# Rescheduling of the Q phase: second-sequence weight merge split in two, last Q transposes moved to other PSUM banks, first FFN operands prepared earlier

A Trainium2 kernel in raw Bass for eight cores, reviewed for correctness before it was run.

## The reference

~~~python
import numpy as np
import jax
import jax.numpy as jnp
def _softmax(x, axis=-1):
    return jax.nn.softmax(x, axis=axis)
def _gelu(x):
    return jax.nn.gelu(x, approximate=True)
def _silu(x):
    return jax.nn.silu(x)
def _sigmoid(x):
    return jax.nn.sigmoid(x)
def _layernorm(x, axis=-1, eps=1e-5):
    m = jnp.mean(x, axis=axis, keepdims=True)
    v = jnp.var(x, axis=axis, keepdims=True)
    return (x - m) / jnp.sqrt(v + eps)
def _scatter_add(tgt, idx, src, axis=0):
    return tgt.at[idx].add(src)
def _segment_sum(src, seg, n):
    return jax.ops.segment_sum(src, seg, n)
kernel_name = 'mk_seq_postln_d1_jaxref_1024_168f1f'
def setup_inputs(seed: int = 0):
    np.random.seed(seed)
    _w = jnp.asarray
    def _L0_attn_setup():
        import jax, jax.numpy as jnp
        import numpy as np
        EMBED_DIM = 1024
        NUM_HEADS = 16
        HEAD_DIM = EMBED_DIM // NUM_HEADS
        def _kernel_exp(x):
            return jnp.exp(x - jnp.max(x, axis=-1, keepdims=True))
        key = jax.random.key(seed)
        ks = jax.random.split(key, 9)
        s = 1.0 / np.sqrt(EMBED_DIM)
        inp = {'x': jax.random.normal(ks[0], (4, 8192, EMBED_DIM), dtype=jnp.float32)}
        for i, name in enumerate(['q', 'k', 'v', 'o']):
            inp[f'W{name}'] = jax.random.uniform(ks[1 + 2 * i], (EMBED_DIM, EMBED_DIM), jnp.float32, -s, s)
            inp[f'b{name}'] = jax.random.uniform(ks[2 + 2 * i], (EMBED_DIM,), jnp.float32, -s, s)
        return inp
    _L0_attn_in = _L0_attn_setup()
    def _L0_ffn_setup():
        import jax, jax.numpy as jnp
        import numpy as np
        EPS = 1e-05
        def _quantize(W):
            gamma = jnp.mean(jnp.abs(W))
            return jnp.clip(jnp.round(W / (gamma + EPS)), -1.0, 1.0)
        key = jax.random.key(seed)
        k_x, k_w1, k_b1, k_w2, k_b2 = jax.random.split(key, 5)
        n_embd = 1024
        d_ff = 4 * n_embd
        B, S = (4, 4096)
        bound1 = 1.0 / np.sqrt(n_embd)
        bound2 = 1.0 / np.sqrt(d_ff)
        x = jax.random.normal(k_x, (B, S, n_embd), dtype=jnp.float32)
        W1 = jax.random.uniform(k_w1, (d_ff, n_embd), jnp.float32, -bound1, bound1)
        b1 = jax.random.uniform(k_b1, (d_ff,), jnp.float32, -bound1, bound1)
        W2 = jax.random.uniform(k_w2, (n_embd, d_ff), jnp.float32, -bound2, bound2)
        b2 = jax.random.uniform(k_b2, (n_embd,), jnp.float32, -bound2, bound2)
        return {'x': x, 'W1': W1, 'b1': b1, 'W2': W2, 'b2': b2}
    _L0_ffn_in = _L0_ffn_setup()
    _d = {
        "L0_attn_x": _L0_attn_in["x"],
        "L0_attn_Wq": _L0_attn_in["Wq"],
        "L0_attn_bq": _L0_attn_in["bq"],
        "L0_attn_Wk": _L0_attn_in["Wk"],
        "L0_attn_bk": _L0_attn_in["bk"],
        "L0_attn_Wv": _L0_attn_in["Wv"],
        "L0_attn_bv": _L0_attn_in["bv"],
        "L0_attn_Wo": _L0_attn_in["Wo"],
        "L0_attn_bo": _L0_attn_in["bo"],
        "L0_ffn_W1": _L0_ffn_in["W1"],
        "L0_ffn_b1": _L0_ffn_in["b1"],
        "L0_ffn_W2": _L0_ffn_in["W2"],
        "L0_ffn_b2": _L0_ffn_in["b2"],
    }
    _x0 = _d["L0_attn_x"]
    _d["L0_attn_x"] = jax.random.normal(jax.random.fold_in(jax.random.key(seed), 1), (16, 2048, 1024), dtype=_x0.dtype)
    del _x0
    return _d
def reference(L0_attn_x, L0_attn_Wq, L0_attn_bq, L0_attn_Wk, L0_attn_bk, L0_attn_Wv, L0_attn_bv, L0_attn_Wo, L0_attn_bo, L0_ffn_W1, L0_ffn_b1, L0_ffn_W2, L0_ffn_b2):
    def _L0_attn_ref(x, Wq, bq, Wk, bk, Wv, bv, Wo, bo):
        import jax, jax.numpy as jnp
        import numpy as np
        EMBED_DIM = 1024
        NUM_HEADS = 16
        HEAD_DIM = EMBED_DIM // NUM_HEADS
        def _kernel_exp(x):
            return jnp.exp(x - jnp.max(x, axis=-1, keepdims=True))
        b, s, e = x.shape
        def proj(W, bias):
            return (x @ W.T + bias).reshape(b, s, NUM_HEADS, HEAD_DIM).transpose(0, 2, 1, 3)
        q = proj(Wq, bq)
        k = proj(Wk, bk)
        v = proj(Wv, bv)
        q_kern = _kernel_exp(q)
        k_kern = _kernel_exp(k)
        kv = jnp.einsum('bhsd,bhse->bhde', k_kern, v)
        k_sum = jnp.sum(k_kern, axis=2)
        denom = jnp.einsum('bhqd,bhd->bhq', q_kern, k_sum) + 1e-06
        y = jnp.einsum('bhqd,bhde->bhqe', q_kern, kv) / denom[..., None]
        y = y.transpose(0, 2, 1, 3).reshape(b, s, e)
        return y @ Wo.T + bo
    def _L0_ffn_ref(x, W1, b1, W2, b2):
        import jax, jax.numpy as jnp
        import numpy as np
        EPS = 1e-05
        def _quantize(W):
            gamma = jnp.mean(jnp.abs(W))
            return jnp.clip(jnp.round(W / (gamma + EPS)), -1.0, 1.0)
        Wq1 = _quantize(W1)
        Wq2 = _quantize(W2)
        h = jax.nn.relu(jnp.einsum('bsd,fd->bsf', x, Wq1) + b1)
        out = jnp.einsum('bsf,df->bsd', h, Wq2) + b2
        return out
    x = L0_attn_x
    x = _layernorm(x + _L0_attn_ref(x, L0_attn_Wq, L0_attn_bq, L0_attn_Wk, L0_attn_bk, L0_attn_Wv, L0_attn_bv, L0_attn_Wo, L0_attn_bo), axis=-1)
    x = _layernorm(x + _L0_ffn_ref(x, L0_ffn_W1, L0_ffn_b1, L0_ffn_W2, L0_ffn_b2), axis=-1)
    return x
~~~

## The kernel before

This version passed the check below.

Parts that the change does not touch are left out, as marked.

~~~python
import numpy as np
import concourse.bass as bass
import concourse.mybir as mybir
from concourse.bass_utils import run_bass_kernel_spmd
from concourse.alu_op_type import AluOpType
F32 = mybir.dt.float32
BF16 = mybir.dt.bfloat16
F16 = mybir.dt.float16
F8 = mybir.dt.float8e4
AF = mybir.ActivationFunctionType
AX = mybir.AxisListType
OP = AluOpType
NCORES = 8
NSEQ = 2
S = 2048
D = 1024
H = 16
HD = 64
NP = 8
F4 = 4096
F4C = 32
NT = 16
NTT = NSEQ * NT
NG = 8
NJ = 16
NPAIR = NG * NJ
NS = 8
NU = 16
EPS_LN = 1e-5
EPS_Q = 1e-5
EPS_DEN = 1e-6
# ... lines 32 to 34 left out
H_LIN = 1100.0
H_FULL = 2.0 ** 20
NSLAB = 64
AT_COM = 0
AT_W = 1376
AT_WV = AT_W + 57344
AT_X = AT_WV + 57344
AT_KV = AT_X + 31744
AT_RA = AT_KV + 8256
AT_B1 = 66976
AT_RB = AT_B1 + 65536
SB_END = 212864
# ... lines 47 to 52 left out
NQOP = 8 * NJ
NM = 16
# ... lines 55 to 87 left out
def build_program():
    nc = bass.Bass("TRN2", target_bir_lowering=False)
    xfm = nc.dram_tensor("xfm", [NSEQ, NP, 128, S], F32, kind="ExternalInput").ap()
    xtm = nc.dram_tensor("xtm", [NSEQ, NT, 128, D], F32, kind="ExternalInput").ap()
    wqT = nc.dram_tensor("wqT", [NP, 128, D], F32, kind="ExternalInput").ap()
    wkT = nc.dram_tensor("wkT", [NP, 128, D], F32, kind="ExternalInput").ap()
    wvT = nc.dram_tensor("wvT", [NP, 128, D], F32, kind="ExternalInput").ap()
    woT = nc.dram_tensor("woT", [NP, 128, D], F32, kind="ExternalInput").ap()
    w1r = nc.dram_tensor("w1r", [F4C, 128, NP, 128], F32, kind="ExternalInput").ap()
    w2r = nc.dram_tensor("w2r", [F4C, 128, D], F32, kind="ExternalInput").ap()
    bqd = nc.dram_tensor("bqd", [D], F32, kind="ExternalInput").ap()
    bkd = nc.dram_tensor("bkd", [D], F32, kind="ExternalInput").ap()
    bvd = nc.dram_tensor("bvd", [D], F32, kind="ExternalInput").ap()
    bod = nc.dram_tensor("bod", [D], F32, kind="ExternalInput").ap()
    b1d = nc.dram_tensor("b1d", [128, F4C], F32, kind="ExternalInput").ap()
    b2d = nc.dram_tensor("b2d", [D], F32, kind="ExternalInput").ap()
    out = nc.dram_tensor("out", [NSEQ, NT, 128, D], F32, kind="ExternalOutput").ap()
    w1t = nc.dram_tensor("w1t", [NJ, 128, 7, 512], F8, kind="Internal").ap()
    w2t = nc.dram_tensor("w2t", [7, 128, NJ, 512], F8, kind="Internal").ap()
    x1td = nc.dram_tensor("x1td", [NG, 128, NP, 512], F32, kind="Internal").ap()
    wqd = nc.dram_tensor("wqd", [7, 128, 2, 4, 512], BF16, kind="Internal").ap()
    wod = nc.dram_tensor("wod", [NP, 128, 2, D], BF16, kind="Internal").ap()
    x1bd = nc.dram_tensor("x1bd", [NTT, 128, D], F32, kind="Internal").ap()
    hd = nc.dram_tensor("hd", [NG, 4, 2, 128, NJ, 128], F32, kind="Internal").ap()
    ksum_hbm = nc.dram_tensor("ksum_hbm", [NSEQ, D], F32, kind="Internal").ap()
    gam_hbm = nc.dram_tensor("gam_hbm", [3, 1], F32, kind="Internal").ap()
    def stack(at, end, specs):
        got, open_ = {}, []
        if at:
            g = nc.sbuf_tensor(f"pad{at}_{specs[0][0]}", [128, at // 4], F32)
# ... lines 118 to 120 left out
        for name, shape, dt in specs:
            g = nc.sbuf_tensor(name, shape, dt)
# ... lines 123 to 256 left out
    def ps(name):
        g = nc.psum_tensor(name, [128, 512], F32)
# ... lines 259 to 261 left out
    PB = [ps(f"p{i}") for i in range(8)]
    p0, p1, p2, p3, p4, p5, p6, p7 = PB
    mbank = (p4, p5, p6, p7)
    def mk(name):
        g = nc.semaphore(name)
# ... lines 267 to 293 left out
    v_gfin, v_bmx, v_thr, v_qlt, v_qt = mk("v_gfin"), mk("v_bmx"), mk("v_thr"), mk("v_qlt"), mk("v_qt")
    v_ke, v_ve, v_qe = mk("v_ke"), mk("v_ve"), mk("v_qe")
    v_km, v_qm, v_kva, v_kvb, v_ksr = (mk(f"v_{n}") for n in ("km", "qm", "kva", "kvb", "ksr"))
    v_kvt, v_ml, v_qd, v_qn, v_qTl = (mk(f"v_{n}") for n in ("kvt", "ml", "qd", "qn", "qTl"))
    v_o, v_ln1, v_db1, v_xt, v_xo, v_v2 = mk("v_o"), mk("v_ln1"), mk("v_db1"), mk("v_xt"), mk("v_xo"), mk("v_v2")
    v_f = mk("v_f")
    v_hs, v_hl, v_u, v_ln2 = mk("v_hs"), mk("v_hl"), mk("v_u"), mk("v_ln2")
# ... lines 301 to 312 left out
        kind, k = uses[b][n - 1]
        return {"wq": (v_qwl, 7 * (k + 1)), "wo": (v_wol, k + 1), "q": (v_qt, k + 1)}[kind]
    def n_sum(p, j):
        return 2 * j + p + 1 if p < 2 else 8 + 4 * (p - 2) + j + 1
    def n_half(p, i):
        return 2 * i + p + 1 if p < 2 else 14 + 7 * (p - 2) + i + 1
    X_NEED = (1, 3, 3, 4, 5, 6, 7)
    def token_tile(n, r):
        return 2 * n + 1 - r
    def tiles(u):
        g, s = divmod(u, 2)
        return 4 * g + s, 4 * g + 2 + s
    def sync_program(e):
        def load_x(w):
            si, i = divmod(w % NM, NS)
            if w >= 2:
                e.wait_ge(t_x, 7 * (w - 1))
            for buf, sem, t in ((xa, d_xa, 2 * i), (xb, d_xb, 2 * i + 1)):
                e.dma_start(out=buf[w % 2][:], in_=xfm[si, :, :, t * 128:(t + 1) * 128].rearrange("c p t -> p c t")
# ... lines 332 to 340 left out
        def load_wq(i):
            e.wait_ge(t_k, 7 * (NM - 1) + i + 1)
            e.dma_start(out=wqT_[:, i, :, :, :], in_=wqd[i, :, :, :, :]).then_inc(d_wkq[i], 16)
        def load_wo(si, prs):
            for pr in prs:
                if si == 0 and pr >= 6:
# ... lines 347 to 366 left out
        def load_xt(n, r):
            if n:
                e.wait_ge(v_o, 2 * (2 * (n - 1) + r) + 2)
            t = token_tile(n, r)
            e.dma_start(out=xt[r][:], in_=xtm[t // NT, t % NT, :, :]).then_inc(d_xt[r], 16)
# ... lines 372 to 376 left out
        def load_w1(j):
            e.dma_start(out=w1s[:, j, :, :, :].rearrange("p o c f -> p o (c f)"),
                        in_=w1t[j, :, :, :]).then_inc(d_w1[j // 4], 16)
        def load_quarters(g):
            for b in range(2):
                e.wait_ge(d_x1t[b], 16 * (2 * g + 2))
# ... lines 383 to 465 left out
        for b in range(2):
            e.wait_ge(d_w1t[b], 16 * NJ // 2)
        load_wo(0, range(6))
        load_xt(0, 0)
        load_xt(0, 1)
        for n in range(NM):
            if n + 2 < NM:
                load_x(NM + n + 2)
            if n == 1:
                load_wo(0, range(6, NP))
            if n == NS + 1:
                load_wo(1, range(4, NP))
            if n:
                load_xt(n, 0)
                load_xt(n, 1)
            if n == NS - 1:
                load_ksrep(1)
            if n == 4:
                load_wo(1, range(4))
        load_quarters(0)
        e.wait_ge(t_qtr, 4 * NM)
        for j in range(4):
            load_w1(j)
        e.wait_ge(t_o, 2 * NM)
        for j in range(4, 8):
            load_w1(j)
        for P in range(NPAIR):
            g, j = divmod(P, NJ)
            if j == 0 and g + 1 < NG:
                load_quarters(g + 1)
            if P == 0:
                for k in range(8, NJ):
# ... lines 498 to 550 left out
    def tensor_program(e):
# ... lines 552 to 562 left out
        def k_product(m, i):
# ... lines 564 to 574 left out
            elif i == 6:
                e.wait_ge(v_ke, 6 * m + 3)
            product(m, i, wkT_, PB[B1_BANK[i]], i in (4, 6), 0 if m == 0 else None).then_inc(t_k, 1)
        def v_product(m, i):
            if i == 0 and m:
# ... lines 580 to 593 left out
            elif i == 6:
                e.wait_ge(v_ve, 5 * m + 3)
            product(m, i, wvT_, PB[4 + B1_BANK[i]], i in (4, 6), 2 if m == 0 else None).then_inc(t_x, 1)
        def q_product(n, i):
            if n == 0:
# ... lines 599 to 602 left out
            if i == 0:
                e.wait_ge(v_ke, 6 * NM) if n == 0 else e.wait_ge(v_qe, 6 * (n - 1) + 4)
            elif i == 1 and n:
                e.wait_ge(v_qe, 6 * (n - 1) + 5)
            elif i == 3 and n:
                e.wait_ge(v_qe, 6 * n)
            elif i == 4:
                e.wait_ge(s_qs1, n + 1)
            elif i == 5:
                e.wait_ge(v_qe, 6 * n + 1)
            elif i == 6:
                e.wait_ge(v_qe, 6 * n + 3)
            product(NM + n, i, wqT_, PB[B1_BANK[i]], i in (4, 6)).then_inc(t_x, 1)
        def kv(m):
            e.wait_ge(s_kexp, 2 * m + 2)
            e.wait_ge(v_ve, 5 * m + 5)
            e.wait_ge(s_v11, m + 1)
            for r in range(2):
                for pr in range(8):
                    off = (pr % 3) * 129
                    last = e.matmul(PB[4 + pr // 3][:, off:off + 129], kk[r][:, pr * 128:(pr + 1) * 128],
                                    vp[r][:, pr * 129:(pr + 1) * 129], start=(r == 0 and pr % 3 == 0),
                                    stop=(r == 1 and (pr % 3 == 2 or pr == 7)))
            last.then_inc(t_kv, 1)
        def k_sums(si):
            e.wait_ge(v_kva, 24 * (si + 1))
# ... lines 629 to 632 left out
            e.transpose(p7[0:8, 0:128], kvacc[si][:].rearrange("p (a b) -> p a b", b=129)[:, :, 128],
                        ident[:]).then_inc(t_kst, 1)
        def kv_transposed(si, banks):
            e.wait_ge(g_kvz, 16 * (si + 1))
            if si == 0:
                e.wait_ge(v_kva, 3 * NM)
                e.wait_ge(v_ksr, 2)
            else:
                e.wait_ge(v_qe, 12)
            for rr in range(2):
                for k in range(4):
                    pr = 4 * rr + k
                    last = e.transpose(banks[rr][:, k * 128:(k + 1) * 128],
                                       kvacc[si][:, pr * 129:pr * 129 + 128], ident[:])
                last.then_inc(t_kvt, 1)
        def merged(si):
            e.wait_ge(v_kvt, 2 * si + 2)
            if si:
                e.wait_ge(s_x1T, 4 * NS)
            for k in range(16):
                pr, hf = divmod(k, 2)
                n = 16 * si + k
                if k >= 4:
                    e.wait_ge(v_ml, n - 3)
                if k == 0:
                    e.wait_ge(d_wo6, 16 * (10 if si else 6))
                if hf == 0 and si == 0 and pr >= 6:
                    e.wait_ge(d_wo[pr % 2], 16)
                if hf == 0 and si == 1 and pr >= 4:
                    e.wait_ge(d_wvq[pr - 4], 48)
                bank = mbank[k % 4]
                cols = slice(hf * 512, hf * 512 + 512)
                e.matmul(bank[:, :], kvTh[:, pr, :], wo_at(si, pr)[:, 0, cols], start=True, stop=False)
                e.matmul(bank[:, :], kvTh[:, pr, :], wo_at(si, pr)[:, 1, cols], start=False, stop=False)
                e.matmul(bank[:, :], kvTl[:, pr, :], wo_at(si, pr)[:, 0, cols], start=False, stop=True).then_inc(t_m, 1)
        def q_transposed(n, r):
            e.wait_ge(v_qn, 2 * n + r + 1)
            if n == 0:
                e.wait_ge(v_ml, 16)
            else:
                e.wait_ge(v_o, 4 * (n - 1) + 2 * r + 2)
            for rr in range(2):
                for k in range(4):
                    c = 4 * rr + k
                    last = e.transpose(PB[4 + 2 * r + rr][:, k * 128:(k + 1) * 128],
                                       qs[r][:, c * 128:(c + 1) * 128], ident[:])
                last.then_inc(t_qtr, 1)
        def o_proj(n, r):
            si = n // NS
            e.wait_ge(v_qTl, 4 * n + 2 * r + 2)
            if 1 <= n <= NM - 2:
                e.wait_ge(s_x1T, 4 * (n - 1) + 2 * r + 2)
            pa, pb, qh, ql = PB[4 + 2 * r], PB[5 + 2 * r], qTh[r], qTl[r]
            for c in range(NP):
                if n % NS == 0 and c in (0, NP - 1):
                    e.wait_ge(v_ml, 16 * si + (14 if c == 0 and r == 0 else 16))
                if n == 0 and r == 0 and c == 5:
                    q_transposed(0, 1)
                sp = c == NP - 1
                e.matmul(pa[:, :], qh[:, c, :], mh[:, c, 0:512], start=(c == 0), stop=False)
                e.matmul(pb[:, :], qh[:, c, :], mh[:, c, 512:1024], start=(c == 0), stop=False)
                e.matmul(pa[:, :], qh[:, c, :], ml[:, c, 0:512], start=False, stop=False)
                e.matmul(pb[:, :], qh[:, c, :], ml[:, c, 512:1024], start=False, stop=False)
                e.matmul(pa[:, :], ql[:, c, :], mh[:, c, 0:512], start=False, stop=sp)
                last = e.matmul(pb[:, :], ql[:, c, :], mh[:, c, 512:1024], start=False, stop=sp)
            last.then_inc(t_o, 1)
        def x1_transposed(n, r, banks):
            e.wait_ge(s_ln1, 6 * (2 * n + r + 1))
            if n < NM - 2:
                e.wait_ge(v_qTl, 4 * (n + 1) + 2 * r + 2)
            elif n == NM - 2:
                e.wait_ge(v_qe, 6 * NM)
            for rr in range(2):
                for k in range(4):
                    c = 4 * rr + k
                    last = e.transpose(banks[rr][:, k * 128:(k + 1) * 128],
                                       x1[r][:, c * 128:(c + 1) * 128], ident[:])
                last.then_inc(t_x1, 1)
        def ffn1(P):
            g, j = divmod(P, NJ)
            banks = PB[4 * (P % 2):4 * (P % 2) + 4]
            for i in range(7):
                bank = banks[B1_BANK[i]]
                if i == 0:
                    if g == 0 and j % 4 == 0:
                        e.wait_ge(d_w1[j // 4], 64)
                    if P == 0:
                        e.wait_ge(v_qe, 6 * NM)
                        e.wait_ge(s_x1T, 4 * (NM - 2) + 2)
                    elif P == 1:
                        e.wait_ge(v_o, 4 * NM)
                    else:
                        e.wait_ge(s_h11, P - 1)
                elif i == 1 and P >= 2:
                    e.wait_ge(v_f, 5 * (P - 2) + 4)
                elif i == 2:
                    if P == 0:
                        e.wait_ge(s_x1T, 4 * (NM - 1))
                    elif P in (2, 4):
                        e.wait_ge(s_x1T, 4 * (NM - 1) + P - 1)
                    elif P >= 3:
                        e.wait_ge(v_f, 5 * (P - 2) + 2)
                elif i == 3:
                    if P in (2, 4):
                        e.wait_ge(s_x1T, 4 * (NM - 1) + P)
                    elif P >= 3:
                        e.wait_ge(v_f, 5 * (P - 2) + 5)
# ... lines 740 to 748 left out
                for c in range(4):
                    e.matmul(bank[:, 0:256], w1s[:, j, i, c, :], boph[g % 2][:, i, c, :],
                             start=(not adds and c == 0), stop=False, skip_group_check=adds)
                    last = e.matmul(bank[:, 0:256], w1s[:, j, i, c, :], bopl[g % 2][:, i, c, :],
                                    start=False, stop=(c == 3), skip_group_check=adds)
                last.then_inc(t_p, 1)
        def ffn2(u):
            banks = PB[4 * (u % 2):4 * (u % 2) + 4]
            ops = ((fA11, lA11, 1), (fS2, lS2, 3), (fS3, lS3, 3), (fS1, lS1, 4),
                   (fA22[u % 2], lA22, 5), (fA12, lA12, 6), (fS4, lS4, 7))
            for i in range(7):
# ... lines 760 to 792 left out
                for c in range(NJ):
                    e.matmul(bank[:, :], hi[:, c, :], w2op(i)[:, c, :], start=(not adds and c == 0), stop=False, skip_group_check=adds)
                    last = e.matmul(bank[:, :], lo[:, c, :], w2op(i)[:, c, :], start=False, stop=(c == NJ - 1), skip_group_check=adds)
                last.then_inc(t_u, 1)
        for m in range(NM):
            for i in range(7):
# ... lines 799 to 812 left out
        for n in range(NM):
            for i in range(7):
                q_product(n, i)
                if i == 2:
                    if n == 0:
                        kv(NM - 1)
                    elif n >= 2:
                        q_transposed(n - 1, 0)
                        q_transposed(n - 1, 1)
                elif i == 4:
                    if n == 0:
                        k_sums(1)
                    elif n >= 2:
                        x1_transposed(n - 2, 0, (p4, p5))
                elif i == 5:
                    if n == 1:
                        kv_transposed(0, (p6, p7))
                    elif n >= 2:
                        x1_transposed(n - 2, 1, (p6, p7))
            if n == 1:
                merged(0)
                q_transposed(0, 0)
                kv_transposed(1, (p2, p3))
            if n == NS + 1:
                merged(1)
            if n:
                o_proj(n - 1, 0)
                o_proj(n - 1, 1)
        x1_transposed(NM - 2, 0, (p0, p1))
        q_transposed(NM - 1, 0)
        q_transposed(NM - 1, 1)
        o_proj(NM - 1, 0)
        x1_transposed(NM - 2, 1, (p2, p3))
        o_proj(NM - 1, 1)
        for P in range(NPAIR):
            if P in (2, 4):
                e.wait_ge(v_f, 5 * (P - 2) + 5)
                x1_transposed(NM - 1, P // 2 - 1, (p2, p3))
            ffn1(P)
        for u in range(NU):
            ffn2(u)
    def scalar_program(e):
        def w_hi(p, i):
# ... lines 856 to 867 left out
            c = 2 * (p % 2)
            e.activation((wkT_, wvT_)[p // 2][:, i, 0, c:c + 2, :], t[n][:], AF.Identity).then_inc(s_wh, 1)
        def wq_hi(c, i):
            n = 7 * c + i
# ... lines 872 to 879 left out
            src = (wsl[0][:, 0:512], wt2[:], wsl[0][:, 512:1024], wt1[:], wsl[1][:, 0:512], wt2[:],
                   wsl[1][:, 512:1024])[i]
            e.activation(wring[:, n % 4, 0, :], src, AF.Identity).then_inc(s_qwh, 1)
        def wo_hi(k):
            b = k % 2
# ... lines 885 to 890 left out
            e.activation(wring[:, 2 * b, :, :].rearrange("p a b -> p (a b)"), wsl[b][:],
                         AF.Identity).then_inc(s_woh, 1)
        def gamma_slab(g):
            e.wait_ge(d_gsl[g % 2], 16 * (g // 2 + 1))
# ... lines 895 to 902 left out
            for g in gams(m, slot):
                gamma_slab(g)
        def kv_hi(si):
            e.wait_ge(t_m, 16) if si else None
            banks = (p2, p3) if si else (p6, p7)
            for rr in range(2):
                e.wait_ge(t_kvt, 2 * si + rr + 1)
                e.activation(kvTh[:, 4 * rr:4 * rr + 4, :].rearrange("p a b -> p (a b)"), banks[rr][:, :],
                             AF.Identity).then_inc(s_kvt, 1)
        def m_hi(si):
            if si:
                e.wait_ge(t_o, 2 * NS)
            for k in range(16):
                pr, hf = divmod(k, 2)
                e.wait_ge(t_m, 16 * si + k + 1)
                e.activation(mh[:, pr, hf * 512:hf * 512 + 512], mbank[k % 4][:, :], AF.Identity).then_inc(s_mh, 1)
        def k_exp(m, r):
            e.wait_ge(v_km, 3 * (2 * m + r) + 3)
            e.activation(kk[r][:], kk[r][:], AF.Exp).then_inc(s_kexp, 1)
        def k_start(m):
            e.wait_ge(t_k, 7 * m + 1)
            if m:
                e.wait_ge(v_ke, 6 * m)
            e.activation(u2k[:], p0[:, :], AF.Identity).then_inc(s_ks1, 1)
        def v_start(m):
            e.wait_ge(t_x, 7 * m + 1)
            if m:
                e.wait_ge(v_ve, 5 * m)
            e.activation(u2v[:], p4[:, :], AF.Identity).then_inc(s_vs1, 1)
        def v_c11(m):
            e.wait_ge(t_x, 7 * m + 5)
            if m:
                e.wait_ge(t_kv, m)
            e.activation(vp[1][:].rearrange("p (a b) -> p a b", b=129)[:, 0:4, 0:128],
                         p4[:, :].rearrange("p (a b) -> p a b", b=128), AF.Identity).then_inc(s_v11, 1)
        def q_start(n):
            e.wait_ge(t_x, 7 * (NM + n) + 1)
            if n:
                e.wait_ge(v_qe, 6 * n)
            else:
                e.wait_ge(t_kv, NM)
            e.activation(u2q[:], p0[:, :], AF.Identity).then_inc(s_qs1, 1)
        def q_exp(n, r):
            e.wait_ge(v_qm, 3 * (2 * n + r) + 3)
            e.activation(qs[r][:], qs[r][:], AF.Exp).then_inc(s_qexp, 1)
        def q_hi(n, r):
            for rr in range(2):
                e.wait_ge(t_qtr, 4 * n + 2 * r + rr + 1)
                if n:
                    e.wait_ge(t_o, 2 * (n - 1) + r + 1)
                e.activation(qTh[r][:, 4 * rr:4 * rr + 4, :].rearrange("p a b -> p (a b)"),
                             PB[4 + 2 * r + rr][:, :], AF.Identity).then_inc(s_qTh, 1)
        def x1_turned(n, r):
            if n < NM - 2:
                banks = PB[4 + 2 * r:6 + 2 * r]
            elif n == NM - 2:
                banks = PB[2 * r:2 * r + 2]
            else:
                banks = (p2, p3)
            for rr in range(2):
                e.wait_ge(t_x1, 4 * n + 2 * r + rr + 1)
                if n:
                    e.wait_ge(d_x1t[r], 16 * n)
                e.activation(x1T[r][:, 4 * rr:4 * rr + 4, :].rearrange("p a b -> p (a b)"), banks[rr][:, :],
                             AF.Identity).then_inc(s_x1T, 1)
        def ln1_sum(n, b):
            k = 2 * n + b
            e.wait_ge(v_o, 2 * k + 2)
            e.activation(junk[:], x1[b][:], AF.Identity, accum_out=lnt[:, b:b + 1]).then_inc(s_ln1, 1)
        def ln1_rest(n, b):
            k = 2 * n + b
# ... lines 974 to 980 left out
            e.wait_ge(s_ln1, 6 * k + 4)
            e.activation(lnt[:, 12 + b:13 + b], lnt[:, 2 + b:3 + b], AF.Identity,
                         scale=lnt[:, 10 + b:11 + b]).then_inc(s_ln1, 1)
            e.wait_ge(s_ln1, 6 * k + 5)
            e.activation(x1[b][:], x1[b][:], AF.Identity, bias=lnt[:, 12 + b:13 + b],
                         scale=lnt[:, 10 + b:11 + b]).then_inc(s_ln1, 1)
        def x_operand_hi(g, i):
            src = (xq[0], tT2, tT3, tT1, xq[2], tN4, xq[3])[i]
            if i == 0:
# ... lines 990 to 996 left out
            else:
                e.wait_ge(v_xt, 4 * g + (0, 2, 3, 1, 0, 4, 0)[i])
            e.activation(boph[g % 2][:, i, :, :], src[:], AF.Identity).then_inc(s_xo, 1)
        def f1_start(P):
            b = P % 2
# ... lines 1002 to 1022 left out
        def ln2_sums(u):
            b = u % 2
            e.wait_ge(v_u, 9 * u + 7)
            e.activation(junk2[:], rb[b][:], AF.Identity, accum_out=lnt2[:, 1:2]).then_inc(s_ln2, 1)
            e.wait_ge(v_u, 9 * u + 9)
            e.wait_ge(s_ln2, 8 * u + 1)
            e.activation(junk2[:], ra[b][:], AF.Identity, accum_out=lnt2[:, 0:1]).then_inc(s_ln2, 1)
        def ln2_rest(u):
            b = u % 2
# ... lines 1032 to 1041 left out
            e.wait_ge(v_ln2, 4 * u + 4)
            e.activation(rb[b][:], rb[b][:], AF.Identity, bias=lnt2[:, 13:14], scale=lnt2[:, 11:12]).then_inc(s_ln2, 1)
            e.activation(ra[b][:], ra[b][:], AF.Identity, bias=lnt2[:, 12:13], scale=lnt2[:, 10:11]).then_inc(s_ln2, 1)
        for i in range(3):
            w_hi(0, i)
# ... lines 1047 to 1070 left out
            k_exp(m, 1)
            side(m, 4)
            side(m, 5)
            side(m, 6)
            v_c11(m)
            side(m, 7)
        for n in range(NM):
            if n >= 2:
                ln1_sum(n - 2, 1)
            q_start(n)
            if n >= 2:
                ln1_rest(n - 2, 1)
            if n == 1:
                kv_hi(0)
                m_hi(0)
                q_hi(0, 0)
                kv_hi(1)
                q_hi(0, 1)
            elif n:
                q_hi(n - 1, 0)
                q_hi(n - 1, 1)
            if n >= 2:
                x1_turned(n - 2, 0)
                x1_turned(n - 2, 1)
            if n == NS + 1:
                m_hi(1)
            q_exp(n, 0)
            q_exp(n, 1)
            if n:
                ln1_sum(n - 1, 0)
                ln1_rest(n - 1, 0)
        x1_turned(NM - 2, 0)
        q_hi(NM - 1, 0)
        q_hi(NM - 1, 1)
        ln1_sum(NM - 2, 1)
        ln1_rest(NM - 2, 1)
        for i in range(4):
            x_operand_hi(0, i)
        x1_turned(NM - 2, 1)
        ln1_sum(NM - 1, 0)
        ln1_rest(NM - 1, 0)
        for i in range(4, 7):
            x_operand_hi(0, i)
        for P in range(NPAIR):
            g, j = divmod(P, NJ)
            if P in (2, 4):
                x1_turned(NM - 1, P // 2 - 1)
            f1_start(P)
            if P == 0:
                ln1_sum(NM - 1, 1)
            elif P == 1:
                ln1_rest(NM - 1, 1)
            late = 3 if g == 0 else 0
            if g + 1 < NG and j - late in (2, 4, 6, 7, 8, 9, 10):
                x_operand_hi(g + 1, (2, 4, 6, 7, 8, 9, 10).index(j - late))
            f1_rest(P)
        for u in range(NU):
# ... lines 1128 to 1131 left out
            if u >= 2:
                e.wait_ge(v_u, 9 * (u - 2) + 1)
            e.activation(s1u[b][:], PB[4 * b][:, :], AF.Identity).then_inc(s_us1, 1)
            if u:
                ln2_rest(u - 1)
        s, v, c = 8 * (NU - 1), 4 * (NU - 1), 9 * (NU - 1)
        e.wait_ge(v_u, c + 7)
        e.activation(junk2[:], rb[1][:], AF.Identity, accum_out=lnt2[:, 1:2]).then_inc(s_ln2, 1)
        e.wait_ge(v_ln2, v + 2)
        e.activation(junk2[:], rb[1][:], AF.Square, scale=LN2_SQ, bias=lnt2[:, 5:6],
# ... lines 1142 to 1146 left out
        e.wait_ge(v_ln2, v + 4)
        e.activation(rb[1][:], rb[1][:], AF.Identity, bias=lnt2[:, 13:14], scale=lnt2[:, 11:12]).then_inc(s_ln2, 1)
        e.wait_ge(v_u, c + 8)
        e.activation(junk2[:, 0:512], ra[1][:, 0:512], AF.Identity, accum_out=lnt2[:, 0:1]).then_inc(s_ln2, 1)
        e.wait_ge(v_ln2, v + 6)
        e.activation(junk2[:, 0:512], ra[1][:, 0:512], AF.Square, scale=LN2_SQ, bias=lnt2[:, 4:5],
                     accum_out=lnt2[:, 6:7]).then_inc(s_ln2, 1)
        e.wait_ge(v_u, c + 9)
        e.activation(junk2[:, 512:1024], ra[1][:, 512:1024], AF.Identity, accum_out=lnt2[:, 1:2]).then_inc(s_ln2, 1)
        e.wait_ge(s_ln2, s + 8)
        e.activation(junk2[:, 512:1024], ra[1][:, 512:1024], AF.Square, scale=LN2_SQ, bias=lnt2[:, 4:5],
# ... lines 1158 to 1167 left out
    def vector_program(e):
# ... lines 1169 to 1459 left out
            e.tensor_copy(ksrow[:, :], p7[0:8, 0:128]).then_inc(v_ksr, 1)
        def kv_lo(si):
            banks = (p2, p3) if si else (p6, p7)
            for rr in range(2):
                e.wait_ge(s_kvt, 2 * si + rr + 1)
                e.scalar_tensor_tensor(kvTl[:, 4 * rr:4 * rr + 4, :].rearrange("p a b -> p (a b)"),
                                       banks[rr][:, :], 1.0,
                                       kvTh[:, 4 * rr:4 * rr + 4, :].rearrange("p a b -> p (a b)"),
                                       op0=OP.mult, op1=OP.subtract).then_inc(v_kvt, 1)
        def m_lo(si):
            for k in range(16):
                pr, hf = divmod(k, 2)
                cols = slice(hf * 512, hf * 512 + 512)
                e.wait_ge(s_mh, 16 * si + k + 1)
                e.scalar_tensor_tensor(ml[:, pr, cols], mbank[k % 4][:, :], 1.0, mh[:, pr, cols],
                                       op0=OP.mult, op1=OP.subtract).then_inc(v_ml, 1)
        def q_u2(n):
            e.wait_ge(t_x, 7 * (NM + n) + 2)
            e.wait_ge(s_qs1, n + 1)
            add(u2q[:], p1[:, :], u2q[:]).then_inc(v_qe, 1)
        def q_u3(n):
            e.wait_ge(t_x, 7 * (NM + n) + 3)
            e.wait_ge(v_qe, 6 * n + 1)
            add(u3q[:], p2[:, :], u2q[:]).then_inc(v_qe, 1)
        def q_c22(n):
            e.wait_ge(t_x, 7 * (NM + n) + 4)
            e.wait_ge(v_qe, 6 * n + 2)
            add(qb[0][:, 512:1024], p3[:, :], u3q[:]).then_inc(v_qe, 1)
        def q_c11(n):
            e.wait_ge(t_x, 7 * (NM + n) + 5)
            if n == 0:
                e.wait_ge(d_bkvq, 48)
            add(qb[1][:, 0:512], p0[:, :], bq_r[:, 0:512]).then_inc(v_qe, 1)
        def q_c21(n):
            e.wait_ge(t_x, 7 * (NM + n) + 6)
            add(qb[0][:, 0:512], p1[:, :], u3q[:]).then_inc(v_qe, 1)
        def q_c12(n):
            e.wait_ge(t_x, 7 * (NM + n) + 7)
            add(qb[1][:, 512:1024], p3[:, :], u2q[:]).then_inc(v_qe, 1)
        def q_bias(n, r):
            e.wait_ge(v_qe, 6 * n + (6 if r else 5))
            cols = slice(512 * r, 1024)
            e.tensor_tensor(qb[r][:, cols], qb[r][:, cols], bq_r[:, cols], op=OP.add).then_inc(v_qm, 1)
# ... lines 1503 to 1522 left out
            e.wait_ge(v_qd, 4 * k + 3)
            e.reciprocal(den[r][:], den[r][:]).then_inc(v_qd, 1)
            e.wait_ge(v_qd, 4 * k + 4)
            e.tensor_tensor(heads(qs[r]), heads(qs[r]), one(den[r]).broadcast_to([128, H, HD]),
                            op=OP.mult).then_inc(v_qn, 1)
        def q_lo(n, r):
            for rr in range(2):
                e.wait_ge(s_qTh, 4 * n + 2 * r + rr + 1)
                e.scalar_tensor_tensor(qTl[r][:, 4 * rr:4 * rr + 4, :].rearrange("p a b -> p (a b)"),
                                       PB[4 + 2 * r + rr][:, :], 1.0,
                                       qTh[r][:, 4 * rr:4 * rr + 4, :].rearrange("p a b -> p (a b)"),
                                       op0=OP.mult, op1=OP.subtract).then_inc(v_qTl, 1)
        def o_out(n, r):
            e.wait_ge(t_o, 2 * n + r + 1)
            e.wait_ge(g_xt, 2 * n + r + 1)
            if n:
                e.wait_ge(t_x1, 4 * (n - 1) + 2 * r + 2)
                e.wait_ge(d_x1b[r], 16 * n)
            for hf in range(2):
                cols = slice(512 * hf, 512 * hf + 512)
                add(x1[r][:, cols], PB[4 + 2 * r + hf][:, :], xt[r][:, cols]).then_inc(v_o, 1)
        def ln1_mean(n, r):
            k = 2 * n + r
            e.wait_ge(s_ln1, 6 * k + 1)
            e.tensor_scalar(lnt[:, 2 + r:3 + r], lnt[:, r:r + 1], -1.0 / D, None, op0=OP.mult).then_inc(v_ln1, 1)
            e.tensor_scalar(lnt[:, 4 + r:5 + r], lnt[:, r:r + 1], -(D ** -1.5), None, op0=OP.mult).then_inc(v_ln1, 1)
        def x_operand(g, k):
            if k in (0, 1, 3, 6):
                if k == 0:
# ... lines 1552 to 1833 left out
        v_c12(NM - 1)
        x_late(NM)
        for n in range(NM):
            w = NM + n + 1
            more = n + 1 < NM
            if n >= 2:
                o_out(n - 2, 1)
            if more:
                x_lo(w, 0)
            if n >= 2:
                ln1_mean(n - 2, 1)
            q_u2(n)
            if n == 1:
                q_norm(0, 0)
            q_u3(n)
            if more:
                x_sum(w, 3)
                x_lo(w, 2)
            if n == 0:
# ... lines 1853 to 1855 left out
            elif n >= 2:
                q_lo(n - 1, 0)
            q_c22(n)
            if n >= 2:
                q_lo(n - 1, 1)
            elif n == 0:
                ks_row(1)
# ... lines 1863 to 1867 left out
                x_lo(w, 3)
            q_c21(n)
            if n == 1:
                kv_lo(0)
            if n != 1:
                q_bias(n, 0)
                q_max(n, 0)
            q_c12(n)
            if n == 1:
                m_lo(0)
                q_lo(0, 0)
                q_norm(0, 1)
                kv_lo(1)
                q_lo(0, 1)
                q_bias(n, 0)
                q_max(n, 0)
            elif n == NS + 1:
                m_lo(1)
            q_bias(n, 1)
            q_max(n, 1)
            if more:
                x_lo(w, 4)
                x_lo(w, 5)
            if n:
                q_norm(n, 0)
            if more:
                x_sum(w, 4)
                x_lo(w, 6)
            if n:
                q_norm(n, 1)
            if n:
                o_out(n - 1, 0)
                ln1_mean(n - 1, 0)
        o_out(NM - 2, 1)
        q_lo(NM - 1, 0)
        q_lo(NM - 1, 1)
        ln1_mean(NM - 2, 1)
        for k in range(6):
            x_operand(0, k)
        o_out(NM - 1, 0)
        ln1_mean(NM - 1, 0)
        for k in range(6, 11):
            x_operand(0, k)
        o_out(NM - 1, 1)
        for P in range(NPAIR):
            g, j = divmod(P, NJ)
            f1_out(P)
            if P == 0:
                ln1_mean(NM - 1, 1)
            late = 3 if g == 0 else 0
            if g + 1 < NG and 2 <= j - late <= 12:
                x_operand(g + 1, j - late - 2)
            for k in w2steps[P]:
                quant_w2(k)
# ... lines 1922 to 1970 left out
    def gpsimd_program(e):
# ... lines 1972 to 2006 left out
        def store_x1T(n, r):
            t = token_tile(n, r)
            e.wait_ge(s_x1T, 4 * n + 2 * r + 2)
            e.dma_start(out=x1td[t // 4, :, :, 128 * (t % 4):128 * (t % 4) + 128], in_=x1T[r][:]).then_inc(d_x1t[r], 16)
        def add_b2(u):
# ... lines 2012 to 2078 left out
        for u in range(NU):
            ta, tb = tiles(u)
            b = u % 2
            last = u == NU - 1
            e.wait_ge(s_ln2, 8 * u + (5 if last else 7))
            e.dma_start(out=out[tb // NT, tb % NT, :, :], in_=rb[b][:]).then_inc(d_ob[b], 16)
            e.wait_ge(s_ln2, 8 * u + (12 if last else 8))
            cols = slice(0, 512 if last else D)
            e.dma_start(out=out[ta // NT, ta % NT, :, cols], in_=ra[b][:, cols]).then_inc(d_oa[b], 16)
# ... lines 2088 to 2161 left out
~~~

## The change

The change removes idle time on the tensor engine in two places. The merge of the second sequence's KV with Wo is split: its first eight blocks run right after the last output projection of sequence 0, and the other eight stay one trip later. At the end of the Q phase, the last tile's Q transposes go to banks p0 to p3 inside `o_proj(NM - 2, 1)`. The first FFN quarters are loaded earlier, so that vector and scalar can start on the FFN operands while the last projections run.

~~~diff
--- before.py
+++ after.py
@@ -318,8 +318,10 @@
         return 2 * i + p + 1 if p < 2 else 14 + 7 * (p - 2) + i + 1
     X_NEED = (1, 3, 3, 4, 5, 6, 7)
     def token_tile(n, r):
         return 2 * n + 1 - r
+    def q_banks(n, r):
+        return PB[2 * r:2 * r + 2] if n == NM - 1 else PB[4 + 2 * r:6 + 2 * r]
     def tiles(u):
         g, s = divmod(u, 2)
         return 4 * g + s, 4 * g + 2 + s
     def sync_program(e):
@@ -472,18 +474,19 @@
             if n + 2 < NM:
                 load_x(NM + n + 2)
             if n == 1:
                 load_wo(0, range(6, NP))
-            if n == NS + 1:
-                load_wo(1, range(4, NP))
+            if n == NM - 1:
+                load_quarters(0)
             if n:
                 load_xt(n, 0)
                 load_xt(n, 1)
+            if n == NS:
+                load_wo(1, range(4, NP))
             if n == NS - 1:
                 load_ksrep(1)
             if n == 4:
                 load_wo(1, range(4))
-        load_quarters(0)
         e.wait_ge(t_qtr, 4 * NM)
         for j in range(4):
             load_w1(j)
         e.wait_ge(t_o, 2 * NM)
@@ -644,15 +647,17 @@
                     pr = 4 * rr + k
                     last = e.transpose(banks[rr][:, k * 128:(k + 1) * 128],
                                        kvacc[si][:, pr * 129:pr * 129 + 128], ident[:])
                 last.then_inc(t_kvt, 1)
-        def merged(si):
+        def merged(si, ks):
             e.wait_ge(v_kvt, 2 * si + 2)
-            if si:
-                e.wait_ge(s_x1T, 4 * NS)
-            for k in range(16):
+            for k in ks:
                 pr, hf = divmod(k, 2)
                 n = 16 * si + k
+                if si and k in (0, 2):
+                    e.wait_ge(v_o, 4 * (NS - 1) + k + 2)
+                elif si and k == 8:
+                    e.wait_ge(s_x1T, 4 * NS)
                 if k >= 4:
                     e.wait_ge(v_ml, n - 3)
                 if k == 0:
                     e.wait_ge(d_wo6, 16 * (10 if si else 6))
@@ -668,27 +673,37 @@
         def q_transposed(n, r):
             e.wait_ge(v_qn, 2 * n + r + 1)
             if n == 0:
                 e.wait_ge(v_ml, 16)
+            elif n == NS:
+                e.wait_ge(v_ml, 24)
+            elif n == NM - 1:
+                e.wait_ge(v_qe, 6 * NM)
             else:
                 e.wait_ge(v_o, 4 * (n - 1) + 2 * r + 2)
+            banks = q_banks(n, r)
             for rr in range(2):
                 for k in range(4):
                     c = 4 * rr + k
-                    last = e.transpose(PB[4 + 2 * r + rr][:, k * 128:(k + 1) * 128],
+                    last = e.transpose(banks[rr][:, k * 128:(k + 1) * 128],
                                        qs[r][:, c * 128:(c + 1) * 128], ident[:])
                 last.then_inc(t_qtr, 1)
         def o_proj(n, r):
             si = n // NS
             e.wait_ge(v_qTl, 4 * n + 2 * r + 2)
             if 1 <= n <= NM - 2:
                 e.wait_ge(s_x1T, 4 * (n - 1) + 2 * r + 2)
+            elif n == NM - 1:
+                e.wait_ge(v_o, 4 * (n - 1) + 2 * r + 2)
             pa, pb, qh, ql = PB[4 + 2 * r], PB[5 + 2 * r], qTh[r], qTl[r]
             for c in range(NP):
                 if n % NS == 0 and c in (0, NP - 1):
                     e.wait_ge(v_ml, 16 * si + (14 if c == 0 and r == 0 else 16))
                 if n == 0 and r == 0 and c == 5:
                     q_transposed(0, 1)
+                if n == NM - 2 and r == 1 and c == 5:
+                    q_transposed(NM - 1, 0)
+                    q_transposed(NM - 1, 1)
                 sp = c == NP - 1
                 e.matmul(pa[:, :], qh[:, c, :], mh[:, c, 0:512], start=(c == 0), stop=False)
                 e.matmul(pb[:, :], qh[:, c, :], mh[:, c, 512:1024], start=(c == 0), stop=False)
                 e.matmul(pa[:, :], qh[:, c, :], ml[:, c, 0:512], start=False, stop=False)
@@ -697,12 +712,10 @@
                 last = e.matmul(pb[:, :], ql[:, c, :], mh[:, c, 512:1024], start=False, stop=sp)
             last.then_inc(t_o, 1)
         def x1_transposed(n, r, banks):
             e.wait_ge(s_ln1, 6 * (2 * n + r + 1))
-            if n < NM - 2:
+            if n < NM - 1:
                 e.wait_ge(v_qTl, 4 * (n + 1) + 2 * r + 2)
-            elif n == NM - 2:
-                e.wait_ge(v_qe, 6 * NM)
             for rr in range(2):
                 for k in range(4):
                     c = 4 * rr + k
                     last = e.transpose(banks[rr][:, k * 128:(k + 1) * 128],
@@ -829,20 +842,20 @@
                         kv_transposed(0, (p6, p7))
                     elif n >= 2:
                         x1_transposed(n - 2, 1, (p6, p7))
             if n == 1:
-                merged(0)
+                merged(0, range(16))
                 q_transposed(0, 0)
                 kv_transposed(1, (p2, p3))
             if n == NS + 1:
-                merged(1)
+                merged(1, range(8, 16))
             if n:
                 o_proj(n - 1, 0)
                 o_proj(n - 1, 1)
+            if n == NS:
+                merged(1, range(8))
+        o_proj(NM - 1, 0)
         x1_transposed(NM - 2, 0, (p0, p1))
-        q_transposed(NM - 1, 0)
-        q_transposed(NM - 1, 1)
-        o_proj(NM - 1, 0)
         x1_transposed(NM - 2, 1, (p2, p3))
         o_proj(NM - 1, 1)
         for P in range(NPAIR):
             if P in (2, 4):
@@ -908,12 +921,12 @@
             for rr in range(2):
                 e.wait_ge(t_kvt, 2 * si + rr + 1)
                 e.activation(kvTh[:, 4 * rr:4 * rr + 4, :].rearrange("p a b -> p (a b)"), banks[rr][:, :],
                              AF.Identity).then_inc(s_kvt, 1)
-        def m_hi(si):
+        def m_hi(si, ks):
             if si:
                 e.wait_ge(t_o, 2 * NS)
-            for k in range(16):
+            for k in ks:
                 pr, hf = divmod(k, 2)
                 e.wait_ge(t_m, 16 * si + k + 1)
                 e.activation(mh[:, pr, hf * 512:hf * 512 + 512], mbank[k % 4][:, :], AF.Identity).then_inc(s_mh, 1)
         def k_exp(m, r):
@@ -950,9 +963,9 @@
                 e.wait_ge(t_qtr, 4 * n + 2 * r + rr + 1)
                 if n:
                     e.wait_ge(t_o, 2 * (n - 1) + r + 1)
                 e.activation(qTh[r][:, 4 * rr:4 * rr + 4, :].rearrange("p a b -> p (a b)"),
-                             PB[4 + 2 * r + rr][:, :], AF.Identity).then_inc(s_qTh, 1)
+                             q_banks(n, r)[rr][:, :], AF.Identity).then_inc(s_qTh, 1)
         def x1_turned(n, r):
             if n < NM - 2:
                 banks = PB[4 + 2 * r:6 + 2 * r]
             elif n == NM - 2:
@@ -1076,14 +1089,16 @@
             side(m, 7)
         for n in range(NM):
             if n >= 2:
                 ln1_sum(n - 2, 1)
+            if n == NS + 1:
+                m_hi(1, range(8))
             q_start(n)
             if n >= 2:
                 ln1_rest(n - 2, 1)
             if n == 1:
                 kv_hi(0)
-                m_hi(0)
+                m_hi(0, range(16))
                 q_hi(0, 0)
                 kv_hi(1)
                 q_hi(0, 1)
             elif n:
@@ -1092,26 +1107,27 @@
             if n >= 2:
                 x1_turned(n - 2, 0)
                 x1_turned(n - 2, 1)
             if n == NS + 1:
-                m_hi(1)
+                m_hi(1, range(8, 16))
             q_exp(n, 0)
             q_exp(n, 1)
             if n:
                 ln1_sum(n - 1, 0)
+                if n == NM - 1:
+                    x_operand_hi(0, 0)
                 ln1_rest(n - 1, 0)
-        x1_turned(NM - 2, 0)
         q_hi(NM - 1, 0)
         q_hi(NM - 1, 1)
+        x_operand_hi(0, 1)
         ln1_sum(NM - 2, 1)
         ln1_rest(NM - 2, 1)
-        for i in range(4):
+        for i in range(2, 7):
             x_operand_hi(0, i)
-        x1_turned(NM - 2, 1)
+        x1_turned(NM - 2, 0)
         ln1_sum(NM - 1, 0)
         ln1_rest(NM - 1, 0)
-        for i in range(4, 7):
-            x_operand_hi(0, i)
+        x1_turned(NM - 2, 1)
         for P in range(NPAIR):
             g, j = divmod(P, NJ)
             if P in (2, 4):
                 x1_turned(NM - 1, P // 2 - 1)
@@ -1465,10 +1481,10 @@
                 e.scalar_tensor_tensor(kvTl[:, 4 * rr:4 * rr + 4, :].rearrange("p a b -> p (a b)"),
                                        banks[rr][:, :], 1.0,
                                        kvTh[:, 4 * rr:4 * rr + 4, :].rearrange("p a b -> p (a b)"),
                                        op0=OP.mult, op1=OP.subtract).then_inc(v_kvt, 1)
-        def m_lo(si):
-            for k in range(16):
+        def m_lo(si, ks):
+            for k in ks:
                 pr, hf = divmod(k, 2)
                 cols = slice(hf * 512, hf * 512 + 512)
                 e.wait_ge(s_mh, 16 * si + k + 1)
                 e.scalar_tensor_tensor(ml[:, pr, cols], mbank[k % 4][:, :], 1.0, mh[:, pr, cols],
@@ -1528,9 +1544,9 @@
         def q_lo(n, r):
             for rr in range(2):
                 e.wait_ge(s_qTh, 4 * n + 2 * r + rr + 1)
                 e.scalar_tensor_tensor(qTl[r][:, 4 * rr:4 * rr + 4, :].rearrange("p a b -> p (a b)"),
-                                       PB[4 + 2 * r + rr][:, :], 1.0,
+                                       q_banks(n, r)[rr][:, :], 1.0,
                                        qTh[r][:, 4 * rr:4 * rr + 4, :].rearrange("p a b -> p (a b)"),
                                        op0=OP.mult, op1=OP.subtract).then_inc(v_qTl, 1)
         def o_out(n, r):
             e.wait_ge(t_o, 2 * n + r + 1)
@@ -1839,8 +1855,10 @@
             if n >= 2:
                 o_out(n - 2, 1)
             if more:
                 x_lo(w, 0)
+            if n == NS + 1:
+                m_lo(1, range(8))
             if n >= 2:
                 ln1_mean(n - 2, 1)
             q_u2(n)
             if n == 1:
@@ -1873,17 +1891,17 @@
                 q_bias(n, 0)
                 q_max(n, 0)
             q_c12(n)
             if n == 1:
-                m_lo(0)
+                m_lo(0, range(16))
                 q_lo(0, 0)
                 q_norm(0, 1)
                 kv_lo(1)
                 q_lo(0, 1)
                 q_bias(n, 0)
                 q_max(n, 0)
             elif n == NS + 1:
-                m_lo(1)
+                m_lo(1, range(8, 16))
             q_bias(n, 1)
             q_max(n, 1)
             if more:
                 x_lo(w, 4)
@@ -1896,19 +1914,21 @@
             if n:
                 q_norm(n, 1)
             if n:
                 o_out(n - 1, 0)
+                if n == NM - 1:
+                    x_operand(0, 0)
                 ln1_mean(n - 1, 0)
+        x_operand(0, 1)
+        x_operand(0, 2)
+        q_lo(NM - 1, 0)
         o_out(NM - 2, 1)
-        q_lo(NM - 1, 0)
         q_lo(NM - 1, 1)
         ln1_mean(NM - 2, 1)
-        for k in range(6):
+        for k in range(3, 11):
             x_operand(0, k)
         o_out(NM - 1, 0)
         ln1_mean(NM - 1, 0)
-        for k in range(6, 11):
-            x_operand(0, k)
         o_out(NM - 1, 1)
         for P in range(NPAIR):
             g, j = divmod(P, NJ)
             f1_out(P)
~~~

## The check

The check is the build for the chip, then a run in the instruction-level simulator with its race detector on. The run must end, and the outputs must be finite and agree with the reference within bounds. The ways it can end:

A. it passes
B. a data race: two accesses to the same memory (SBUF, PSUM or DRAM) that nothing orders, a PSUM bank conflict among them
C. a semaphore race: a wait that different increments can meet, or an increment or clear that is not ordered with a wait and can change what the wait sees
D. deadlock or hang: instructions wait on each other for ever, whether the build finds the cycle, the simulator stops, or the run times out
E. NaN or inf turns up in an output or on the way
F. wrong values: finite, but they differ from the reference by more than the check allows
G. a read of memory that was never written or still holds another tile's data, or an access out of bounds
H. the build refuses the kernel: no space, an operand or instruction that the hardware rules do not allow, or a check of the builder such as low-precision accumulation
I. the chip stops the program with an error

## The review, before the run

Constants: NM=16, NS=8. The `v_o` count after `o_out(n,r)` is 4n+2r+2. `v_ml`, `s_mh` and `t_m` each gain 16 per sequence.

**Split merge, PSUM side (safe).**
- `merged(1, range(8))` follows `o_proj(7,1)`. At k=0 it waits `v_o` >= 30 (`o_out(7,0)` has read p4/p5), and at k=2 it waits 32 (p6/p7).
- `q_transposed(8, r)` waits `v_ml` >= 24, which is exactly the first eight `m_lo` blocks.
- The second half waits `s_x1T` >= 32 at k=8, so `x1_turned(7,1)` has read its banks.
- `o_proj(8)` still waits 30/32. `mh` is protected by `t_o >= 2 * NS`.
- Together these keep engines apart per bank, as the Trainium skill's PSUM page requires.

**Split merge, engine order (least trusted).** Tensor runs `o_proj(7,1)`, then `merged(1, range(8))`, and only then `q_product(9,0)`. From k=4 on, `e.wait_ge(v_ml, n - 3)` needs `v_ml` >= 17, which is the first `m_lo(1, ...)`.
- Scalar is fine: at n=9, `m_hi(1, range(8))` sits before `q_start(9)`, which needs product (9,0).
- Vector at n=9 runs `o_out(7,1)`, then `x_lo(w, 0)` with w=26, and only then `m_lo(1, range(8))`.
- The body of `x_lo` is left out, but the schedule says much about it. The calls for operands 2 to 6 come in the order in which the previous tile's products release them: operand 2 after `q_u3`, operand 3 after `q_c22`, operands 4 to 6 after `q_c12`. `X_NEED` has products start on partly prepared operands. Both point to a single operand set.
- With a single set, operand 0 of w=26 cannot be overwritten until product w=25, which is `q_product(9,0)`, has read it. That wait is `t_x` >= 176, either in `x_lo` or in whatever writes the high half first.
- The cycle is then: tensor at merge block k=4 waits for `v_ml` 17; vector stands in `x_lo(26,0)` waiting for `t_x` 176; that product lies behind the merge on tensor.
- The old order had no such cycle, because the whole merge came after `q_product(9,6)` and `m_lo(1)` came after `q_c12(9)`.
- Only a second buffer for operand 0 would close this suspicion, and no visible line shows one.

**Tail of the Q phase (counts close).**
- `q_transposed(15, r)` waits `v_qe` >= 96, so p0 to p3 have been read, and `v_qn` 31/32. Those `q_norm` calls come before `o_out(14,0)` on vector and do not need the half-finished `o_proj(14,1)`.
- `q_hi` and `q_lo` both read through `q_banks`.
- `x1_transposed(14, r)` waits `v_qTl` 62/64 before it reuses p0/p1 and p2/p3.
- `o_proj(15, r)` waits `v_o` 58/60.
- `ffn1(0)` waits `s_x1T` 58 and 60, so `x1_turned(14, ...)` has finished with its banks.
- Hi/lo order: `x_operand_hi(0,1)` needs `v_xt` 2, met by `x_operand(0,1)`. `x_operand_hi(0,2)` needs 3, met by `x_operand(0,3)`. No loop appears there.

**Earlier DMA and overlays.**
- `load_quarters(0)` used to follow `load_xt(15,1)` (`v_o` >= 60). It now follows only `load_xt(14,1)` (`v_o` >= 56), so it can overlap `q_product(15)` unless a wait in its left-out lines forbids it. If `xq` lies over the product operands, that is a race unless such a wait is there. If it lies over drained `xa`/`xb`, it is safe. The layout is not visible.
- `x_operand(0,0)` and `x_operand_hi(0,0)` now run after `o_out(14,0)`. `t_o` 29 then implies that all Q products are done, so an overlay on `wqT_` is safe. One on `qs` would not be.
- `load_wo(1, range(4, NP))` keeps the `v_o` >= 32 ordering and loses only the wait inside `load_x(27)`.

**Numerics.** The arithmetic, shapes and dtypes are unchanged.

The possible cycle at trip 9 would be reached before any race at trip 15.

Chances: A 0.27, B 0.13, C 0.01, D 0.53, E 0.01, F 0.02, G 0.02, H 0.01, I 0.00.

Forecast: D

## The result

The version deadlocked.

~~~text
DeadlockException: Deadlock detected!
simulate(): machine quiescent with 5 timeline(s) still parked — deadlock:
  core 0 I-22930: parked on SemWait { wait: SyncWait { sync_type: semaphore, id: 186, ant_name: Some("t_x"), wait_mode: sem_ge_imm, wait_value: Some(176), wait_reg: None }, receive_overhead_ns: 11 }
  core 0 I-27869: parked on SemWait { wait: SyncWait { sync_type: semaphore, id: 191, ant_name: Some("t_m"), wait_mode: sem_ge_imm, wait_value: Some(21), wait_reg: None }, receive_overhead_ns: 4 }
  core 0 I-30361: parked on SemWait { wait: SyncWait { sync_type: semaphore, id: 211, ant_name: Some("s_ln1"), wait_mode: sem_ge_imm, wait_value: Some(96), wait_reg: None }, receive_overhead_ns: 8 }
  core 0 I-463: parked on SemWait { wait: SyncWait { sync_type: semaphore, id: 191, ant_name: Some("t_m"), wait_mode: sem_ge_imm, wait_value: Some(22), wait_reg: None }, receive_overhead_ns: 0 }
  core 0 I-6321: parked on SemWait { wait: SyncWait { sync_type: semaphore, id: 240, ant_name: Some("v_ml"), wait_mode: sem_ge_imm, wait_value: Some(17), wait_reg: None }, receive_overhead_ns: 12 }
  Core 0: PE waits for DVE, DVE waits for PE.
  Core 0: PE is stuck at I-6321 (EventSemaphore, just before kernel.py:670): v_ml (Sem240) is 16 and must be >= 17. DVE I-22935 (TensorScalarPtr, kernel.py:1490) would add 1, but comes 5 instructions after I-22930, where DVE is stuck; 15 more instructions would add to it.
  Core 0: DVE is stuck at I-22930 (EventSemaphore, just before kernel.py:1217): t_x (Sem186) is 175 and must be >= 176. PE I-6350 (Matmult, kernel.py:563) would add 1, but comes 29 instructions after I-6321, where PE is stuck; 48 more instructions would add to it.
  Core 0: ACT is stuck at I-27869 (EventSemaphore, just before kernel.py:931): t_m (Sem191) is 20 and must be >= 21. PE I-6324 (Matmult, kernel.py:672) would add 1, but comes 3 instructions after I-6321, where PE is stuck; 11 more instructions would add to it.
  Core 0: PL is stuck at I-30361 (EventSemaphore, just before kernel.py:2026): s_ln1 (Sem211) is 91 and must be >= 96. ACT I-27881 (Activation, kernel.py:988) would add 1, but comes 12 instructions after I-27869, where ACT is stuck; 100 more instructions would add to it.
  Core 0: SP is stuck at I-463 (EventSemaphore, just before kernel.py:360): t_m (Sem191) is 20 and must be >= 22. PE I-6324 (Matmult, kernel.py:672) would add 1, but comes 3 instructions after I-6321, where PE is stuck; 11 more instructions would add to it.
~~~

## The repair

A later version passed the same check. Against the failing version:

~~~diff
--- before.py
+++ after.py
@@ -1848,22 +1848,22 @@
             v_c21(m)
             side(m, 7)
         v_c12(NM - 1)
         x_late(NM)
         for n in range(NM):
             w = NM + n + 1
             more = n + 1 < NM
             if n >= 2:
                 o_out(n - 2, 1)
+            if n == NS + 1:
+                m_lo(1, range(8))
             if more:
                 x_lo(w, 0)
-            if n == NS + 1:
-                m_lo(1, range(8))
             if n >= 2:
                 ln1_mean(n - 2, 1)
             q_u2(n)
             if n == 1:
                 q_norm(0, 0)
             q_u3(n)
             if more:
                 x_sum(w, 3)
                 x_lo(w, 2)
~~~

## Why

**Code order on the two engines.** The tensor program now runs `o_proj(7, 0)`, `o_proj(7, 1)` and `merged(1, range(8))` at the end of trip n=8. Only after those does it reach `q_product(9, 0)`, the first call of trip n=9. The vector program at n=9 (NS + 1) runs `o_out(7, 1)`, then `x_lo(w, 0)` with w = 16 + 9 + 1 = 26, and then `m_lo(1, range(8))`.

**The two waits.**
- In `merged`, `e.wait_ge(v_ml, n - 3)` applies from k=4. With si=1, n = 16 + 4 = 20, so it asks for `v_ml` >= 17. The first merge left `v_ml` at 16, and the first increment beyond that is the first block of `m_lo(1, range(8))`. This is the tool's PE wait: `v_ml (Sem240) is 16 and must be >= 17`.
- `t_x` is raised 7 × 16 = 112 times by the V products and seven times per Q trip. After trip n=8 it stands at 7 × 25 = 175, so 176 is `q_product(9, 0)`. The tool shows DVE parked on exactly that: `t_x (Sem186) is 175 and must be >= 176`. The 48 further increments it names are the rest up to 7 × 32 = 224.

**The cycle.** On PE the wait I-6321 stands 29 instructions before I-6350, which would raise `t_x`. On DVE the wait I-22930 stands five instructions before I-22935, which would raise `v_ml`. Each engine is held in front of the instruction that the other needs. The only call between `o_out(7, 1)` and `m_lo` on vector is `x_lo(26, 0)`, so the `t_x` wait is in it. `o_out` shows no wait on `t_x`.

**The other three parked engines only follow.**
- ACT is in `m_hi` at k=4 and waits for `t_m` 16 + 4 + 1 = 21, while four blocks have brought it to 20.
- Pool waits for `s_ln1` 96, the end of layer norm for (7, 1). That is in `ln1_rest(7, 1)`, which ACT runs after `m_hi` and `q_start(9)`.
- SP waits for `t_m` 22, which is two merge blocks beyond the 20 reached.

**Why the version before had no such cycle.** The whole `merged(1)` came after `q_product(9, 6)`, and `m_lo(1)` came after `q_c12(9)`. `t_x` 176 therefore did not depend on the merge. The change moved half of the merge in front of `q_product(9, 0)` on tensor, and moved the matching `m_lo` only to a place behind `x_lo`.

**The repair.** It moves one statement: `m_lo(1, range(8))` now comes before `x_lo(w, 0)` and still after `o_out(n - 2, 1)`. Vector then raises `v_ml` to 17 and on to 24 without needing `t_x`. The merge finishes, PE reaches `q_product(9, 0)`, and `t_x` becomes 176 for `x_lo(26, 0)`. The place after `o_out(7, 1)` matters as well, because merge block k=2 waits for `v_o` >= 32, which that call produces. This cures the cycle: no wait is removed or weakened.

The rest of the change has nothing to do with the fault. `q_banks`, the earlier `load_quarters(0)`, the moved `load_wo` and the new tail order are all in the version that passed.

**Not settled.** The body of `x_lo` is left out, so its reason for waiting on that product is not shown. Reuse of a single buffer for operand 0 fits. SP's wait at kernel.py:360 is also in left-out lines.

## On a chip

It would hang on a chip as well: apart from the tensor engine's early weight loads, each engine runs its instructions in order, and neither semaphore can reach its value while the other engine is held. The Trainium skill's "Debugging Trainium Hangs" page lists an unsatisfiable set of semaphore waits as a cause of hangs, and its "TensorE: Matmul & The Clock Gate" page says matmuls start and complete in program order, so the engine's reordering of weight loads does not help. No chip run is shown.

## The review in hindsight

The forecast was right and so was the cause. The deciding step was to lay out the vector calls of trip n=9 beside the tensor calls around the moved merge and to put numbers on both: "tensor at merge block k=4 waits for `v_ml` 17; vector stands in `x_lo(26,0)` waiting for `t_x` 176; that product lies behind the merge on tensor." The tool reports those same two values.

The weakest link was the wait inside `x_lo`, which is not visible. The review inferred it from the order in which the `x_lo` calls follow the product waits, and said so. Of its two arguments, that call order is the strong one. `X_NEED`, by its name a list of how many operands a product needs (its use is left out), says nothing by itself about how many buffers there are.

The suspected overlap of `load_quarters(0)` with operand buffers (B at 0.13) did not show as a race. The version with the same early load passed with the race detector on.

## What to carry to other kernels

When a block of work with a feedback wait moves earlier on one engine, list for each other engine in the loop which statements now stand between its last satisfied wait and the increment that the moved block needs. If one of those statements waits for something that the first engine issues only after the moved block, the two deadlock. A bank ring of four needs its consumer by the fifth block, so the consumer has to move ahead of every such wait as well. Working out each wait value and finding the call that produces it can show this without a run.
